# A change to a kernel

A Trainium2 kernel in raw Bass. Each change is traced through the code before it is run; then its result is given, and at the end why.

## The inputs

From the reference program:

~~~python
kernel_name = 'mk_gps_d2_gnn_r16_e8c618'
~~~

The reference program's inputs, by name, type and shape:

~~~text
x: float32 [3125, 256]
src: int32 [100000]
dst: int32 [100000]
edge_type_64: int32 [100000]
edge_weight: float32 [100000]
edge_weight_n2: float32 [100000]
L0_gnn_query_emb: float32 [256]
L0_gnn_Wq: float32 [256, 256]
L0_gnn_bq: float32 [256]
L0_gnn_Wk: float32 [256, 256]
L0_gnn_bk: float32 [256]
L0_gnn_Wv: float32 [256, 256]
L0_gnn_bv: float32 [256]
L0_gnn_rel_w: float32 [64, 64]
L0_gnn_Wo: float32 [256, 256]
L0_gnn_bo: float32 [256]
L0_gnn_gamma: float32 [256]
L0_gnn_beta: float32 [256]
L0_mix_Wq: float32 [4, 256, 256]
L0_mix_Wk: float32 [4, 256, 256]
L0_mix_Wv: float32 [4, 256, 256]
L0_mix_Wo: float32 [4, 256, 256]
L0_mix_bo: float32 [4, 256]
L0_mix_ln1_g: float32 [4, 256]
L0_mix_ln1_b: float32 [4, 256]
L0_mix_W1: float32 [4, 256, 1024]
L0_mix_b1: float32 [4, 1024]
L0_mix_W2: float32 [4, 1024, 256]
L0_mix_b2: float32 [4, 256]
L0_mix_ln2_g: float32 [4, 256]
L0_mix_ln2_b: float32 [4, 256]
L0_ffn_gate_w: float32 [256, 16]
L0_ffn_gate_b: float32 [16]
L0_ffn_w1: float32 [16, 256, 512]
L0_ffn_w2: float32 [16, 256, 512]
L0_ffn_w3: float32 [16, 512, 256]
L1_gnn_gamma: float32 [256]
L1_gnn_beta: float32 [256]
L1_gnn_W_in: float32 [256, 256]
L1_gnn_b_in: float32 [256]
L1_gnn_W_out: float32 [256, 256]
L1_gnn_b_out: float32 [256]
L1_gnn_W_x2i: float32 [512, 512]
L1_gnn_b_x2i: float32 [512]
L1_gnn_W_h2h: float32 [256, 512]
L1_mix_Wqkv: float32 [1536, 256]
L1_mix_Wout: float32 [256, 512]
L1_mix_bout: float32 [256]
L1_ffn_attention_mask: float32 [8, 1, 1, 256]
L1_ffn_wr: float32 [256, 1]
L1_ffn_br: float32 [1]
L1_ffn_w1: float32 [256, 1024]
L1_ffn_b1: float32 [1024]
L1_ffn_w2: float32 [1024, 256]
L1_ffn_b2: float32 [256]
~~~

## The kernel

This version passes the check below. Parts that the changes do not touch are left out, as marked.

~~~python
import struct
import concourse.bass as bass
from concourse import mybir
from contextlib import ExitStack
F32 = mybir.dt.float32
BF16 = mybir.dt.bfloat16
I32 = mybir.dt.int32
ALU = mybir.AluOpType
ACT = mybir.ActivationFunctionType
AX = mybir.AxisListType
ds = bass.ds
N = 3125
D = 256
P = 128
NT = -(-N // P)
TAIL = N - (NT - 1) * P
NU = 4
E = 100000
EP = 125
EC = E // EP
# ... lines 21 to 30 left out
FILL = 16
# ... lines 32 to 38 left out
NP = NT * P
# ... lines 40 to 44 left out
NX, HX, PICK = 16, 512, 2
XT = (PICK * N + NX * (P - 1)) // P
# ... lines 47 to 62 left out
class LinAtt:
# ... lines 64 to 68 left out
        sb = lambda name, shape, dt=F32: k.sb(c, "l_" + name, shape, dt)
# ... lines 70 to 75 left out
        self.row, self.rowT = sb("row", [P, D]), sb("rowT", [P, 2, P])
# ... lines 77 to 105 left out
    def on_dve(self, dve, T, q, u):
        LH, heads = self.LH, self.heads
        wide = lambda x: x.unsqueeze(2).to_broadcast([P, LH, self.LD])
# ... lines 109 to 165 left out
    def finish_dve(self, dve):
        chunks = lambda x: x.rearrange("p (c n) -> p c n", c=2)
        dve.wait_ge(self.s_bd, 1)
        dve.tensor_tensor(self.CD[:, :, :], self.DOT[:, :].rearrange("p (c n) -> p c n", c=self.LC),
                          self.bd[:, :].unsqueeze(1).to_broadcast([P, self.LC, P]), ALU.mult).then_inc(self.s_cd, 1)
# ... lines 171 to 176 left out
        dve.tensor_scalar(self.M2[:, :, :], chunks(self.pt[:, :]), 1.0 / N, None, ALU.mult)
# ... lines 178 to 193 left out
class Kernel:
    def __init__(self, nc, a):
        self.nc, self.a = nc, a
        self.ctx = ExitStack()
        self.sems, self.live = None, []
    def sb(self, ctx, name, shape, dt=F32):
        return ctx.enter_context(self.nc.sbuf_tensor(name, shape, dt))
    def pb(self, ctx, name, shape, dt=F32):
        return ctx.enter_context(self.nc.psum_tensor(name, shape, dt))
    def sem(self, name):
        s = self.sems.enter_context(self.nc.semaphore(name))
        self.live.append(s)
        return s
    def soft_sems(self, name, n):
        return [self.ctx.enter_context(self.nc.semaphore(f"{name}{i}")) for i in range(n)]
    def stage(self, build, *args):
        with ExitStack() as self.sems:
            self.live = []
            build(*args)
            with self.nc.Block() as block:
                @block.gpsimd
                def _(pool):
                    for s in self.live:
                        pool.sem_clear(s)
    def dram(self, name, shape, dt=F32):
        return self.nc.dram_tensor(name, shape, dt, kind="Internal").ap()
    def constants(self):
        nc, c = self.nc, self.ctx
        self.identf = identf = self.sb(c, "identf", [P, P])
        self.identb = identb = self.sb(c, "identb", [P, P], BF16)
        self.ones = ones = self.sb(c, "ones", [P, P])
        self.lower = lower = self.sb(c, "lower", [P, P])
        self.iota_t = iota_t = self.sb(c, "iota_t", [P, P])
        self.eps = eps = self.sb(c, "eps", [P, 1])
        self.zeros = self.sb(c, "zeros", [P, P])
        scratch = ExitStack()
        iota_i = self.sb(scratch, "iota_i", [P, P], I32)
        c_set, c_io = self.sem("c_set"), self.sem("c_io")
        with scratch, nc.Block() as block:
            @block.gpsimd
            def _(pool):
                pool.iota(iota_i[:, :], pattern=[[1, P]], base=0, channel_multiplier=0).then_inc(c_io, 1)
                pool.memset(identf[:, :], 0.0)
                pool.memset(ones[:, :], 1.0)
                pool.memset(eps[:, :], EPS)
                pool.drain()
                pool.affine_select(out=identf[:, :], in_=identf[:, :], compare_op=ALU.not_equal, fill=1.0,
                                   base=0, pattern=[[-1, P]], channel_multiplier=1).then_inc(c_set, 1)
                pool.affine_select(out=lower[:, :], in_=ones[:, :], compare_op=ALU.is_gt, fill=0.0,
                                   base=0, pattern=[[1, P]], channel_multiplier=-1)
            @block.vector
            def _(dve):
                dve.wait_ge(c_io, 1)
                dve.tensor_copy(iota_t[:, :], iota_i[:, :])
                dve.wait_ge(c_set, 1)
                dve.tensor_copy(identb[:, :], identf[:, :])
                dve.memset(self.zeros[:, :], 0.0)
    def finish_stats(self, dve, st, mean, var, n):
        dve.tensor_tensor(mean, st[:, 0:n, 1], st[:, 0:n, 4], ALU.subtract)
        dve.tensor_tensor(var, st[:, 0:n, 2], st[:, 0:n, 5], ALU.add)
        dve.drain()
        dve.tensor_tensor(mean, mean, mean, ALU.mult)
        dve.tensor_scalar(var, var, 1.0 / D, None, ALU.mult)
        dve.drain()
        dve.scalar_tensor_tensor(out=var, in0=mean, scalar=0.25, in1=var, op0=ALU.mult, op1=ALU.add)
        dve.drain()
        dve.tensor_tensor(mean, st[:, 0:n, 1], st[:, 0:n, 4], ALU.add)
        dve.drain()
        return dve.tensor_scalar(mean, mean, 0.5, None, ALU.mult)
    def split3(self, dve, parts, x, rest):
        dve.tensor_copy(parts[0], x)
        dve.drain()
        dve.tensor_tensor(rest, x, parts[0], ALU.subtract)
        dve.drain()
        dve.tensor_copy(parts[1], rest)
        dve.drain()
        dve.tensor_tensor(parts[2], rest, parts[1], ALU.subtract)
    def open_up(self):
        nc, a, XN, RES = self.nc, self.a, self.XN, self.RES
        n = self.sem
        x_in, x_st, x_sd, x_xn, x_set, z_tail = (n(f"x_{x}") for x in ("in", "st", "sd", "xn", "set", "z"))
        s_in, s_pin, s_io, s_cp, s_ior = (n(f"q_{x}") for x in ("in", "pin", "io", "cp", "ior"))
# ... lines 276 to 283 stand in the diff
            X, st = sb("x", [P, NT, D]), sb("stats", [P, NT, 6])
            mean, var, rstd, sq = sb("mean", [P, NT]), sb("var", [P, NT]), sb("rstd", [P, NT]), sb("sq", [P, NT])
            WT, WR = sb("wt", [EP, 2, EC]), sb("wr", [EP, 2, EC])
            CF, CROW = self.CELL, sb("crow", [P, 2, 4 * P])
            DI, SI, TI = sb("di", [P, SW], I32), sb("si", [P, SW], I32), sb("ti", [P, SW], I32)
# ... lines 289 to 297 stand in the diff
            pp = self.pb(c, "q_pp", [P, SW])
            ph, pm = self.pb(c, "q_ph", [P, 512]), self.pb(c, "q_pm", [P, 512])
            parts = [self.REC[:, :, 0:6].rearrange("p e (w j) -> p w e j", j=3)[:, :, :, j] for j in range(3)]
            with nc.Block() as block:
                @block.sync
                def _(sp):
                    sp.wait_ge(z_tail, 1)
                    sp.dma_start(X[:, 0:NT - 1, :], a["x"][0:(NT - 1) * P, :].rearrange("(t p) d -> p t d", p=P)).then_inc(x_in, 16)
                    sp.dma_start(X[0:TAIL, NT - 1, :], a["x"][(NT - 1) * P:N, :]).then_inc(x_in, 16)
                    sp.wait_ge(x_set, 1)
                    self.fill(sp, 0, EARLY)
                    sp.wait_ge(s_cd, 16 * -(-EC // P))
                    sp.wait_ge(s_park, 16)
                @block.gpsimd
                def _(pool):
                    pool.iota(SGI[:, :], pattern=[[0, LOW]], base=0, channel_multiplier=1).then_inc(s_io, 1)
                    pool.iota(FARI[:, :], pattern=[[1, EC]], base=CELLS, channel_multiplier=EC).then_inc(s_io, 1)
                    pool.iota(NKI[:, :], pattern=[[P, NT]], base=0, channel_multiplier=1).then_inc(s_io, 1)
                    pool.iota(PI[:, :], pattern=[[0, 1]], base=0, channel_multiplier=1).then_inc(s_io, 1)
                    pool.iota(CPI[:, :], pattern=[[1, 2]], base=249, channel_multiplier=-2).then_inc(s_io, 1)
                    v = self.bd[:, :].rearrange("p (h d) -> p h d", d=32)
                    pool.affine_select(out=v, in_=self.ones[:, :].rearrange("p (h d) -> p h d", d=32), compare_op=ALU.is_ge, fill=0.0,
                                       base=0, pattern=[[-32, P // 32], [0, 32]], channel_multiplier=1)
                    pool.drain()
# ... lines 322 to 330 stand in the diff
                    dve.memset(self.ZERO[:, :], 0.0).then_inc(x_set, 1)
                    dve.memset(self.blk[:, :], 0)
                    dve.memset(K[:, 0, :], FAR)
                    dve.memset(self.rst[:, :, :], 0.0)
                    dve.wait_ge(s_io, 5)
                    dve.tensor_scalar(CPI[:, :], CPI[:, :], 23, None, ALU.logical_shift_left)
                    for j in range(LOW):
                        dve.tensor_scalar(SGI[:, j:j + 1], SGI[:, j:j + 1], j, 1, ALU.arith_shift_right, ALU.bitwise_and)
                    dve.tensor_copy(self.FARF[:, :], FARI[:, :])
                    dve.drain()
                    dve.tensor_scalar(self.C2[:, :], CPI[:, 0:1].bitcast(F32), 1.5, None, ALU.mult).then_inc(s_cp, 1)
                    dve.tensor_scalar(SG[:, :], SGI[:, :], -2.0, 1.0, ALU.mult, ALU.add)
                    dve.tensor_copy(self.pcol[:, :], PI[:, :])
                    dve.tensor_scalar(NKI[:, :], NKI[:, :], 18, BARE, ALU.logical_shift_left, ALU.bitwise_or)
                    dve.drain()
                    dve.tensor_tensor(SP[:, 1:], SG[:, 0:LOW - 1], SG[:, 1:], ALU.mult)
                    dve.wait_ge(s_in, 48)
                    live = lambda x: x[0:EP, 0:EC]
                    dve.scalar_tensor_tensor(out=CF[:, :], in0=live(SI), scalar=float(NP), in1=live(DI), op0=ALU.mult, op1=ALU.add).then_inc(s_cf, 1)
                    dve.tensor_scalar(live(YI), live(DI), HL - 1, None, ALU.bitwise_and)
                    dve.drain()
                    dve.tensor_copy(dp[:, :], live(YI))
                    dve.drain()
                    dve.tensor_scalar(live(YI), live(DI), 6, None, ALU.arith_shift_right)
                    dve.drain()
                    dve.tensor_copy(dt[:, :], live(YI))
                    dve.drain()
# ... lines 358 to 373 stand in the diff
                            dve.tensor_tensor(sq[:, :], rstd[:, :], rstd[:, :], ALU.mult)
                            dve.drain()
                            dve.scalar_tensor_tensor(out=self.rst[:, :, 2], in0=var[:, :], scalar=float(D), in1=sq[:, :], op0=ALU.mult, op1=ALU.mult)
# ... lines 377 to 386 stand in the diff
                    dve.tensor_scalar(live(DI), live(DI), 18, 1 << 30, ALU.logical_shift_left, ALU.bitwise_or)
# ... lines 388 to 394 stand in the diff
                    dve.tensor_tensor(K[0:EP, 0, 0:EC].bitcast(I32), live(DI), live(TI), ALU.bitwise_or)
                    dve.wait_ge(s_hd, 1)
                    dve.tensor_copy(AI[:, :], pm[:, 0:NT])
                    dve.tensor_scalar(EF[:, :], pm[:, 0:NT], 0.5, float(ROW), ALU.is_lt, ALU.mult)
                    dve.drain()
                    dve.tensor_scalar(AI[:, :], AI[:, :], ROW - 1, None, ALU.bitwise_and)
                    dve.tensor_scalar(EF[:, NT - 1:], EF[:, NT - 1:], self.lower[:, TAIL:TAIL + 1], None, ALU.mult)
                    dve.drain()
                    dve.tensor_scalar(AF[:, :], AI[:, :], -1.0, float(ROW), ALU.mult, ALU.add)
                    dve.drain()
                    dve.tensor_copy(AI[:, :], AF[:, :])
                    dve.drain()
                    dve.tensor_scalar(AI[:, :], AI[:, :], ROW - 1, None, ALU.bitwise_and)
                    dve.drain()
                    dve.tensor_tensor(AF[:, :], AI[:, :], EF[:, :], ALU.add)
                    dve.drain()
                    dve.tensor_tensor(MN[:, :, :], self.iota_t[:, 0:ROW].unsqueeze(1).to_broadcast([P, NT, ROW]), AF[:, :].unsqueeze(2).to_broadcast([P, NT, ROW]), ALU.is_lt)
                    more = K[:, 0, EC:EC + NT * ROW].rearrange("p (t j) -> p t j", j=ROW)
                    dve.drain()
                    dve.copy_predicated(more, MN[:, :, :], NKI[:, :].bitcast(F32).unsqueeze(2).to_broadcast([P, NT, ROW]))
                    dve.drain()
                @block.scalar
                def _(act):
                    for dst, x in ((DI, "dst"), (SI, "src"), (TI, "edge_type_64")):
                        act.dma_start(dst[0:EP, 0:EC], a[x].rearrange("(p e) -> p e", p=EP)).then_inc(s_in, 16)
                    for w, x in enumerate(("edge_weight", "edge_weight_n2")):
                        act.dma_start(WT[:, w, :], a[x].rearrange("(p e) -> p e", p=EP)).then_inc(s_pin, 16)
                    act.activation(ior[:, :, :], self.iota_t[0:EP, 0:HL].unsqueeze(2).to_broadcast([EP, HL, HC]), ACT.Copy).then_inc(s_ior, 1)
                    act.wait_ge(s_cp, 1)
                    act.activation(self.REC[:, :, 6:7], CPI[:, 0:1].bitcast(F32).unsqueeze(1).to_broadcast([EP, EC, 1]), ACT.Copy)
                    self.load_front(act, 0)
                    self.load_back(act, 0)
                    act.wait_ge(s_pin, 32)
                    act.activation(parts[0], WT[:, :, :], ACT.Copy).then_inc(s_p0, 1)
                    for h in range(2):
                        act.wait_ge(s_ct, h + 1)
                        whole = min(4, EC // P - 4 * h)
                        cells = lambda x: x.rearrange("p (q n) -> p q n", n=P)[:, 0:whole, 0:EP]
                        last = act.activation(cells(CROW[:, h, :]), cells(pp[:, h * 512:h * 512 + 512]), ACT.Copy)
                        if whole < 4:
                            rest = slice(whole * P, whole * P + EP)
                            last = act.activation(CROW[0:EC % P, h, rest], pp[0:EC % P, h * 512:h * 512 + 512][:, rest], ACT.Copy)
                        last.then_inc(s_cr, 1)
                        act.wait_ge(s_cr, h + 1)
                        for q in range(4 * h, min(4 * h + 4, -(-EC // P))):
                            rows = min(P, EC - q * P)
                            act.dma_start(self.cell_tab[q * P:q * P + rows, :], CROW[0:rows, h, (q % 4) * P:(q % 4) * P + EP]).then_inc(s_cd, 16)
                    act.wait_ge(x_st, 1)
                    act.activation(rstd[:, :], var[:, :], ACT.Sqrt, bias=self.eps[:, :]).then_inc(x_sd, 1)
                    act.wait_ge(x_xn, NT)
                    act.dma_start(self.xn_tab.rearrange("(t p) d -> p t d", p=P), XN[:, :, :]).then_inc(s_park, 16)
                    act.activation(RES[:, :, :], XN[:, :, :], ACT.Copy)
                    act.wait_ge(s_w1, 1)
                    act.activation(parts[1], WR[:, :, :], ACT.Copy).then_inc(s_p1, 1)
                @block.tensor
                def _(pe):
                    pe.wait_ge(s_cf, 1)
                    for q in range(-(-EC // P)):
                        rows = min(P, EC - q * P)
                        last = pe.transpose(pp[0:rows, q * P:q * P + EP], CF[:, q * P:q * P + rows], self.identf[0:EP, 0:EP])
                        if q == 3:
                            last.then_inc(s_ct, 1)
                    last.then_inc(s_ct, 1)
# ... lines 458 to 469 stand in the diff
        return [1 << j for j in reversed(range(max(k - TOP, 0)))]
    def compare(self, dve, g, m):
        old, new = self.KEYS[:, g % 2, :], self.KEYS[:, 1 - g % 2, :]
        low = lambda x: x.rearrange("p (n t m) -> p n t m", t=2, m=m)[:, :, 0, :]
        high = lambda x: x.rearrange("p (n t m) -> p n t m", t=2, m=m)[:, :, 1, :]
        dve.tensor_tensor(low(new), low(old), high(old), ALU.min)
        dve.tensor_tensor(high(new), low(old), high(old), ALU.max).then_inc(self.s_cx, 1)
        dve.drain()
    def flip(self, dve, g, k):
        key = self.KEYS[:, g % 2, :]
        if k == 1:
            x = key.rearrange("p (n t m) -> p n t m", t=2, m=2)[:, :, 1, :]
            dve.tensor_scalar(x, x, -1.0, None, ALU.mult)
        elif k < TOP:
            x = key.rearrange("p (n q m) -> p n q m", q=4, m=1 << (k - 1))[:, :, 1:3, :]
            dve.tensor_scalar(x, x, -1.0, None, ALU.mult)
        elif k == TOP:
            dve.tensor_scalar(key[:, 0:SW // 2], key[:, 0:SW // 2], self.SG[:, 0:1], None, ALU.mult)
            dve.tensor_scalar(key[:, SW // 2:], key[:, SW // 2:], self.SG[:, 0:1], -1.0, ALU.mult, ALU.mult)
        elif k <= TOP + LOW:
            by = self.SP[:, k - TOP:k - TOP + 1] if k < TOP + LOW else self.SG[:, LOW - 1:LOW]
            dve.tensor_scalar(key, key, by, None, ALU.mult).then_inc(self.s_flip, 1)
        dve.drain()
    def sort_on_dve(self, dve):
        g, halves = 0, 0
        self.flip(dve, 0, 1)
        for k in range(1, TOP + LOW + 1):
            if k > TOP:
                yield
                yield
                halves += 2
                dve.wait_ge(self.s_ka, halves)
                for m in self.across(k):
                    self.compare(dve, g, m)
                    g += 1
                    yield
                yield
                yield
                halves += 2
                dve.wait_ge(self.s_ka, halves)
            for m in self.within(k):
                self.compare(dve, g, m)
                g += 1
                if m == 1:
                    self.flip(dve, g, k + 1)
                yield
    def turn_half(self, pe, g, halves):
        need(pe, self.s_ka, halves)
        for b in range(4):
            cols = slice((halves % 2 * 4 + b) * P, (halves % 2 * 4 + b + 1) * P)
            last = pe.transpose(self.turned[:, b * P:(b + 1) * P], self.KEYS[:, g % 2, cols], self.identf[:, :])
        last.then_inc(self.s_tk, 1)
    def sort_on_pe(self, pe):
        g, halves = 0, 0
        for k in range(1, TOP + LOW + 1):
            if k > TOP:
                pe.wait_ge(self.s_flip, k - TOP)
                for _ in range(2):
                    self.turn_half(pe, g, halves)
                    halves += 1
                    yield
                for m in self.across(k):
                    g += 1
                    yield
                pe.wait_ge(self.s_cx, g)
                for _ in range(2):
                    self.turn_half(pe, g, halves)
                    halves += 1
                    yield
            for m in self.within(k):
                g += 1
                yield
    def back_half(self, act, g, halves):
        act.wait_ge(self.s_tk, halves + 1)
        act.activation(self.KEYS[:, g % 2, halves % 2 * (SW // 2):(halves % 2 + 1) * (SW // 2)], self.turned, ACT.Copy).then_inc(self.s_ka, 1)
    def sort_on_act(self, act):
        g, halves = 0, 0
        for k in range(1, TOP + LOW + 1):
            if k > TOP:
                for _ in range(2):
                    self.back_half(act, g, halves)
                    halves += 1
# ... lines 552 to 555 left out
                for _ in range(2):
                    self.back_half(act, g, halves)
                    halves += 1
# ... lines 559 to 562 left out
    def order_rows(self):
# ... lines 564 to 568 left out
        with ExitStack() as c:
# ... lines 570 to 578 left out
            with nc.Block() as block:
# ... lines 580 to 594 left out
                def _(dve):
# ... lines 596 to 614 left out
                    halves = lambda x: x.rearrange("p (f c) -> p f c", f=2)
                    dve.tensor_tensor(halves(LW[:, :]), halves(first), BI[:, :].unsqueeze(2).to_broadcast([P, 2, P]), ALU.subtract)
                    dve.drain()
                    dve.tensor_copy(LB[:, :], LW[:, :])
                    dve.tensor_copy(TF[:, :], halves(LW[:, :])[:, :, 0])
# ... lines 620 to 623 left out
                    dve.tensor_scalar(VB[:, :], SIDX[:, :, :].rearrange("r p b -> r (p b)"), N - 0.5, -BIG, ALU.is_gt, ALU.mult)
# ... lines 625 to 649 left out
    def place_pairs(self, pool, count):
        for _ in range(count):
            if self.placed < EC:
# ... lines 653 to 667 left out
    def fill(self, eng, first, end):
        rows = NP // FILL
        for b in range(first, end):
            table, done = self.pairs[b // FILL], self.s_zero[b // FILL]
            part = table[b % FILL * rows * NP:(b % FILL + 1) * rows * NP, :].rearrange("(p d) c -> p (d c)", p=P).rearrange("p (k z) -> p k z", z=NZ)
            eng.dma_start(part, self.ZERO[:, :].unsqueeze(1).to_broadcast([P, 2 * rows * NP // P // NZ, NZ])).then_inc(done, 16)
# ... lines 674 to 756 left out
    def att_rows(self, keep):
# ... lines 758 to 760 left out
        s_set, s_rel, s_oh, s_q, s_k, s_sc, s_d, s_ex, s_va, s_vw, s_a, s_ev = (n(f"a_{x}") for x in (
# ... lines 762 to 767 left out
        with ExitStack() as c:
# ... lines 769 to 784 left out
            with nc.Block() as block:
                @block.sync
                def _(sp):
                    for half in range(2):
                        sp.dma_start(relf[half * NREL:(half + 1) * NREL, :], a["L0_gnn_rel_w"]).then_inc(s_rel, 16)
                    def step(i, u):
                        on, t, r = tile(i, u, 0, UB, RB)
                        if on and r % HB2 == 0:
                            h = t // HB2 % AHEAD
                            need(sp, s_oh, t // HB2 - AHEAD + 1)
# ... lines 795 to 804 left out
                def _(pool):
                    for t in range(RB):
# ... lines 807 to 811 left out
                        for j in range(ROW):
                            pool.indirect_dma_start(KV[t % UB][:, j, :], None, self.kv_tab, bass.IndirectOffsetOnAxis(self.SIDX[:, t * ROW + j:t * ROW + j + 1], 0),
                                                    bounds_check=N - 1, oob_is_err=False).then_inc(s_got[t % UB], 16)
                @block.vector
                def _(dve):
# ... lines 817 to 825 left out
                    for half in range(2):
                        part = slice(half * NREL, (half + 1) * NREL)
# ... lines 828 to 830 left out
                    def onehots(q):
# ... lines 832 to 834 left out
                        for w, here in enumerate((self.pcol, pc2)):
                            dve.tensor_scalar(ohT[:, h, w, :, :], dlb[:, g, :, :], here[:, :], None, ALU.is_equal)
                        dve.tensor_scalar(otT[:, h, :, :], tyb[:, g, :, :], pc64[:, :], None, ALU.is_equal).then_inc(s_oh, 1)
# ... lines 838 to 840 left out
                    for q in range(RB // 2 + 1):
# ... lines 842 to 844 left out
                        for t in both if on else ():
                            dve.wait_ge(s_q, t + 1)
                            dve.wait_ge(s_got[t % UB], 16 * ROW * (t // UB + 1))
                            dve.tensor_tensor(byhead(t1[:, t % 2, :, :]), byhead(KV[t % UB][:, :, 0:D]), rel[t % NQ].unsqueeze(2).to_broadcast(deep), ALU.add)
                        for t in range(2 * q - 2, 2 * q) if q else ():
                            v = t % NV
                            dve.wait_ge(s_ex, q)
                            dve.tensor_tensor(VW[:, v, 0:HV, :, 0:HD], KV[t % UB][:, 0:HV, D:].rearrange("p j (h d) -> p j h d", h=HEADS),
                                              VW[:, v, 0:HV, :, HD:].to_broadcast([P, HV, HEADS, HD]), ALU.mult).then_inc(s_vw, 1)
                        if on:
                            dve.drain()
                            for t in both:
                                dve.tensor_tensor(t1[:, t % 2, :, :], t1[:, t % 2, :, :], pq[t % NQ][:, 0:D].unsqueeze(1).to_broadcast([P, ROW, D]), ALU.mult).then_inc(s_k, 1)
# ... lines 858 to 863 left out
                            dve.tensor_tensor(x, x, self.VB[:, ds(2 * q * ROW, 2 * ROW)].rearrange("p (x j) -> p x j", x=2).unsqueeze(3).to_broadcast([P, 2, ROW, HEADS]), ALU.add)
# ... lines 865 to 867 left out
                            dve.tensor_tensor(x, x, top.unsqueeze(2).to_broadcast([P, 2, ROW, HEADS]), ALU.subtract).then_inc(s_d, 1)
# ... lines 869 to 887 left out
                def _(pe):
# ... lines 889 to 891 left out
                    def step(i, u):
# ... lines 893 to 895 left out
                        if on:
                            b, h, g = t % NQ, t // HB2 % NH, t % HB2
                            if g == 0:
                                pe.wait_ge(s_oh, t // HB2 + 1)
# ... lines 900 to 922 left out
    def tail_bias(self, dve, g):
        these = self.RES[:, g * self.GT:(g + 1) * self.GT, :]
        dve.tensor_tensor(these, these, self.fbrow.unsqueeze(1).to_broadcast([P, self.GT, D]), ALU.add)
# ... lines 926 to 996 left out
    def att_nodes(self):
# ... lines 998 to 1002 left out
        s_oh, s_sc, s_pv, s_acc = (n(f"n_{x}") for x in ("oh", "sc", "pv", "acc"))
# ... lines 1004 to 1007 left out
        with ExitStack() as c:
# ... lines 1009 to 1035 left out
            dirs = (slice(None), slice(None, None, -1))
            with nc.Block() as block:
# ... lines 1038 to 1059 left out
                def _(dve):
# ... lines 1061 to 1092 left out
                    dve.tensor_copy(ends[:, 2:4, 1:], ends[:, 2:4, 0:1].to_broadcast([P, 2, HEADS - 1]))
# ... lines 1094 to 1125 left out
                    def step(i, u):
# ... lines 1127 to 1129 left out
                        if on:
                            need(dve, s_pv, t - (UB - 1))
                            dve.tensor_scalar(oh[:, r % UB, :], self.iota_t[:, 0:P], self.DLC[:, at(t)], None, ALU.is_equal).then_inc(s_oh, 1)
# ... lines 1133 to 1173 left out
                def _(pe):
# ... lines 1175 to 1207 left out
                    def step(i, u):
                        on, t, r = tile(i, u, 1, 2 * UB, RB)
                        if on:
                            pe.wait_ge(s_oh, t + 1)
# ... lines 1212 to 1219 left out
    def att_out(self):
# ... lines 1221 to 1228 left out
        with ExitStack() as c:
# ... lines 1230 to 1234 left out
            row, alt, rowT = sb("rows", [P, 2, D]), sb("alt", [P, 2, D]), sb("rowT", [P, 2, 2, P])
# ... lines 1236 to 1239 left out
            with nc.Block() as block:
                @block.sync
                def _(sp):
# ... lines 1243 to 1245 left out
                    for g in range(NT // 5):
                        part = slice(g * 5, g * 5 + 5)
# ... lines 1248 to 1250 left out
                    sp.dma_start(X[0:TAIL, NT - 1, :], a["x"][(NT - 1) * P:N, :]).then_inc(s_x, 16)
# ... lines 1252 to 1261 left out
                def _(dve):
                    dve.memset(X[:, NT - 1, :], 0.0).then_inc(s_x, 1)
                    dve.tensor_scalar(none[:, :, :], total, 0.0, None, ALU.is_equal)
# ... lines 1265 to 1268 left out
                    def step(i, u):
                        on, t, r = tile(i, u, 0, NU, NT)
                        if on:
# ... lines 1272 to 1275 left out
                            dve.tensor_tensor(heads(alt[:, b, :]), heads(VS[:, at(t), :].squeeze(1)), none[:, at(t), :].squeeze(1).unsqueeze(2).to_broadcast([P, HEADS, HD]), ALU.mult)
# ... lines 1277 to 1342 left out
    def load_front(self, eng, layer):
# ... lines 1344 to 1346 left out
        for j, x in enumerate(("ln1_g", "ln1_b")):
            eng.dma_start(self.cols[:, 2 * j:2 * j + 2], w(x).rearrange("(c p) -> p c", p=P)).then_inc(self.s_front, 16)
        eng.dma_start(self.brow[:, 0, :], w("bo").partition_broadcast(P)).then_inc(self.s_front, 16)
    def load_back(self, eng, layer):
        w = lambda x: self.a["L0_mix_" + x][at(layer), :].squeeze(0)
        for first, size, x in ((4, 2, "ln2_g"), (6, 2, "ln2_b"), (8, 8, "b1")):
            eng.dma_start(self.cols[:, first:first + size], w(x).rearrange("(c p) -> p c", p=P)).then_inc(self.s_back, 16)
        eng.dma_start(self.brow[:, 1, :], w("b2").partition_broadcast(P)).then_inc(self.s_back, 16)
        eng.dma_start(self.Wo[:, :, :], self.a["L0_mix_Wo"][at(layer), :, :].squeeze(0).rearrange("(c p) f -> p c f", p=P)).then_inc(self.s_back, 16)
    def mix0(self):
# ... lines 1357 to 1364 left out
        S = {x: n("m_" + x) for x in names}
        S0 = dict(zip(("pc0", "pc1", "pwf"), self.soft_sems("m_first", 3)))
        s = lambda x: S0[x] if x in S0 else S[x]
        with ExitStack() as c:
# ... lines 1369 to 1371 left out
            g1, b1, g2, b2, bf = (self.cols[:, x:x + k] for x, k in ((0, 2), (2, 2), (4, 2), (6, 2), (8, FC)))
            mean, rstd = sb("mean", [P, NT]), sb("rstd", [P, NT])
            row, rowT = sb("rows", [P, 2, D]), sb("rowT", [P, 2, 2, P])
# ... lines 1375 to 1387 left out
            crow, same, place = sb("crow", [EP, 2, MT, EP]), sb("same", [EP, 2, 2, MT, EP], BF16), sb("place", [EP, 2, MT])
# ... lines 1389 to 1392 left out
            met = [banks[b][0:EP, 0:8 * MT].rearrange("p (e j) -> p e j", j=8) for b in (6, 7)]
# ... lines 1394 to 1398 left out
            for layer in range(LAYERS):
# ... lines 1400 to 1410 left out
                def load_cells(eng, m):
                    need(eng, s("dE"), m - 1)
                    eng.dma_start(crow[:, m % 2, :, :], self.cell_tab[edges(m), :].partition_broadcast(EP)).then_inc(cell(m), 16)
                def compare_cells(dve, m):
                    dve.wait_ge(cell(m), 16 * (m // 2) + 16)
                    need(dve, s("dP"), m - 1)
                    dve.tensor_tensor(same[:, m % 2, 0, :, :], crow[:, m % 2, :, :], self.CELL[:, edges(m)].unsqueeze(2).to_broadcast([EP, MT, EP]), ALU.is_equal)
                    twins = lambda x: x.rearrange("p (q w) n -> p q w n", w=2)
                    for w in range(2):
                        other = self.CELL[:, edges(m)].rearrange("p (q w) -> p q w", w=2)[:, :, 1 - w]
                        last = dve.tensor_tensor(twins(same[:, m % 2, 1, :, :])[:, :, w, :], twins(crow[:, m % 2, :, :])[:, :, w, :], other.unsqueeze(2).to_broadcast([EP, MT // 2, EP]), ALU.is_equal)
# ... lines 1422 to 1444 left out
                with nc.Block() as block:
# ... lines 1446 to 1481 left out
                    def _(dve):
# ... lines 1483 to 1489 left out
                        def step(i, u):
# ... lines 1491 to 1498 left out
                            if on:
                                dve.wait_ge(s("mm"), t + 1)
                                dve.tensor_copy(VX[:, at(t), :, 0:P], pv[r % 2].rearrange("p (c n) -> p c n", c=2)).then_inc(s("v"), 1)
                                rows = slice(0, TAIL if isinstance(t, int) and t == NT - 1 else P)
                                need(dve, s("cm"), t)
                                dve.wait_ge(s("qk"), t + 1)
                                dve.tensor_tensor(CM[rows, :], CM[rows, :], QK[rows, at(t), D:], ALU.max).then_inc(s("cm"), 1)
                                dve.tensor_tensor(H[:, at(t), :], H[:, at(t), :], brow[:, 0, :].unsqueeze(1), ALU.add)
# ... lines 1507 to 1536 left out
                        def step(i, u):
# ... lines 1538 to 1550 left out
                            if on0:
                                dve.tensor_tensor(mh(QD[:, b0, :]), mh(QK[:, at(t0), 0:D].squeeze(1)), qm[:, b0, :].unsqueeze(2).to_broadcast([P, MH, MD]), ALU.subtract).then_inc(s("qd"), 1)
                            dve.drain()
                            if on:
                                dve.tensor_tensor(mh(QE[:, b, :]), mh(QE[:, b, :]), qs[:, b, :].unsqueeze(2).to_broadcast([P, MH, MD]), ALU.mult).then_inc(s("qr"), 1)
# ... lines 1556 to 1569 left out
                        def rows(g):
# ... lines 1571 to 1576 left out
                            dve.tensor_tensor(these, these, brow[:, 1, :].unsqueeze(1).to_broadcast([P, GT, D]), ALU.add)
                            dve.drain()
                        rows(0)
                        for g in range(NG + 1):
# ... lines 1581 to 1592 left out
                            if g + 1 < NG:
                                rows(g + 1)
# ... lines 1595 to 1659 left out
                    def _(pe):
# ... lines 1661 to 1690 left out
                        def step(i, u):
                            on, t, r = tile(i, u, 0, NU, NT)
                            if on:
                                pe.wait_ge(s("ek"), t + 1)
                                first, final = isinstance(t, int) and t == 0, isinstance(t, int) and t == NT - 1
                                rows = slice(0, TAIL if final else P)
                                for ch in range(2):
                                    last = pe.matmul(pcx[ch], EK[rows, r % 2, ch * P:(ch + 1) * P], VX[rows, at(t), ch, :], start=first, stop=final)
# ... lines 1699 to 1774 left out
    def route(self, ctx, xs_tab):
# ... lines 1776 to 1780 left out
        s_in, s_st, s_sd, s_xn, s_tr, s_tt, s_mm, s_lg, s_d, s_e, s_oh, s_pf, s_z, s_slot, s_turn = (n(f"r_{x}") for x in (
            "in", "st", "sd", "xn", "tr", "tt", "mm", "lg", "d", "e", "oh", "pf", "z", "slot", "turn"))
        s_sc = self.soft_sems("r_sc", NU)
        with ExitStack() as c:
# ... lines 1785 to 1799 left out
            wide = lambda x: x.unsqueeze(2).to_broadcast([P, NT, NX])
            iota_e = self.iota_t[:, 0:NX].unsqueeze(1).to_broadcast([P, NT, NX])
            with nc.Block() as block:
# ... lines 1803 to 1810 left out
                def _(dve):
# ... lines 1812 to 1822 left out
                    for m, oh in ((m1, OH1), (m2, OH2)):
# ... lines 1824 to 1831 left out
                        dve.tensor_tensor(oh[:, :, :], iota_e, wide(ix[:, :]), ALU.is_equal)
# ... lines 1833 to 1838 left out
                    dve.tensor_tensor(OH[:, :, :], OH1[:, :, :], OH2[:, :, :], ALU.add).then_inc(s_oh, 1)
# ... lines 1840 to 1872 left out
                    dve.tensor_tensor(TMP[:, :, :], TMP[:, :, :], tb[:, :].unsqueeze(1).to_broadcast([P, NT, NX]), ALU.add)
# ... lines 1874 to 1895 left out
                def _(pe):
# ... lines 1897 to 1914 left out
                    pe.wait_ge(s_oh, 1)
# ... lines 1916 to 1918 left out
                def _(pool):
# ... lines 1920 to 1922 left out
                    def step(i, u):
                        on, t, r = tile(i, u, 0, NU, NT)
                        if on:
                            rows = TAIL if isinstance(t, int) and t == NT - 1 else P
                            need(pool, s_sc[r], i * 32)
                            for j in range(2):
                                pool.sem_inc(s_turn, 1)
                                pool.indirect_dma_start(xs_tab, bass.IndirectOffsetOnAxis(SLOT[0:rows, t, j:j + 1], 0), XN[0:rows, t, :], None).then_inc(s_sc[r], 16)
# ... lines 1931 to 1934 left out
    def experts(self, xs_tab, ys_tab):
        nc, a, XTILE = self.nc, self.a, self.XTILE
        n = self.sem
        HC = HX // P
# ... lines 1939 to 1942 left out
        with ExitStack() as c:
# ... lines 1944 to 1946 left out
            W1, W2, W3 = sb("W1", [P, XU, 2, HX]), sb("W2", [P, XU, 2, HX]), sb("W3", [P, XU, HC, D])
            sl, hid, hidT, ys = sb("sl", [P, 2, HX]), sb("hid", [P, 2, HX]), sb("hidT", [P, 2, HC, P]), sb("ys", [P, 2, D])
            pt = pb("pt", [P, 2, P])
            ph1, ph2 = [pb(f"ph1{b}", [P, HX]) for b in range(2)], [pb(f"ph2{b}", [P, HX]) for b in range(2)]
            pht = pb("pht", [P, HC, P])
            py = [pb(f"py{b}", [P, D]) for b in range(2)]
            with nc.Block() as block:
# ... lines 1954 to 2017 left out
                def _(pe):
                    def step(i, u):
# ... lines 2020 to 2026 left out
                        if on:
# ... lines 2028 to 2031 left out
                            for W, ph in ((W1, ph1), (W2, ph2)):
                                for ch in range(2):
                                    last = pe.matmul(ph[b][:, :], xT[:, b, ch, :], W[:, r, ch, :], start=ch == 0, stop=ch == 1)
                            last.then_inc(s_h, 1)
                        on, t, r = tile(i, u, 2, XU, XT)
                        if on:
                            pe.wait_ge(s_hid, t + 1)
                            need(pe, s_ht, t)
                            for f in range(HC):
# ... lines 2041 to 2043 left out
                        if on:
# ... lines 2045 to 2048 left out
                            for f in range(HC):
                                last = pe.matmul(py[b][:, :], hidT[:, b, f, :], W3[:, r, f, :], start=f == 0, stop=f == HC - 1)
# ... lines 2051 to 2084 left out
    def batch_norm(self, HB, FIO):
# ... lines 2086 to 2091 left out
        with ExitStack() as c:
# ... lines 2093 to 2101 left out
            with nc.Block() as block:
# ... lines 2103 to 2115 left out
                def _(pool):
                    self.place_pairs(pool, EC - self.placed)
# ... lines 2118 to 2121 left out
                def _(dve):
                    self.norm_rows(dve, rmean[:, :], rstd[:, :], s_st, s_rt, s_xn)
                    dve.wait_ge(s_sum, 1)
                    dve.tensor_scalar(mean[:, :], psum[:, :], 1.0 / N, None, ALU.mult)
# ... lines 2126 to 2144 left out
                def _(act):
# ... lines 2146 to 2151 left out
                    act.activation(var[:, :], pvar[:, :], ACT.Sqrt, scale=1.0 / N, bias=self.eps[:, :]).then_inc(s_sd, 1)
# ... lines 2153 to 2160 left out
                def _(pe):
                    for t in range(NT):
                        rows = slice(0, TAIL if t == NT - 1 else P)
                        pe.wait_ge(s_xn, t + 1)
                        last = pe.matmul(psum[:, :], self.ones[rows, :], XN[rows, t, :], start=t == 0, stop=t == NT - 1)
                    last.then_inc(s_sum, 1)
                    def step(i, u):
                        on, t, r = tile(i, u, 0, NU, NT)
                        if on:
                            first, final = isinstance(t, int) and t == 0, isinstance(t, int) and t == NT - 1
                            rows = slice(0, TAIL if final else P)
                            pe.wait_ge(s_sqr, t + 1)
                            last = pe.matmul(pvar[:, :], self.ones[rows, :], sq[rows, r % 2, :], start=first, stop=final)
# ... lines 2174 to 2196 left out
    def load_strip(self, sp, t, place):
        PC = 2 * NP // 4
# ... lines 2199 to 2203 left out
    def add_tables(self, pool, t, j, place):
        PC = 2 * NP // 4
        strip = place[:, :, :].rearrange("p t d -> p (t d)")
        pool.wait_ge(self.s_whole[0 if place is self.RES else 1], j * 16 + 16)
        for q in range(4):
            cols = slice(q * PC, (q + 1) * PC)
            pool.wait_ge(self.s_part[q % 2], t * 32 + (q // 2 * 16 + 16))
            pool.tensor_tensor(strip[:, cols], strip[:, cols], self.PART[:, q % 2, :], ALU.add).then_inc(self.s_sum, 1)
# ... lines 2212 to 2317 left out
    def gates(self, HB, FIO, AIN):
# ... lines 2319 to 2322 left out
        with ExitStack() as c:
# ... lines 2324 to 2330 left out
            pm = [pb(f"pm{b}", [P, D]) for b in range(2)]
            with nc.Block() as block:
# ... lines 2333 to 2347 left out
                def _(dve):
                    for t in range(NT + 1):
# ... lines 2350 to 2353 left out
                        if t:
# ... lines 2355 to 2357 left out
                            dve.tensor_tensor(RES[:, e, :], RES[:, e, :], pm[b][:, :], ALU.add)
# ... lines 2359 to 2383 left out
                def _(pe):
                    ones, ident = self.ones[0:1, :], self.identf[:, :]
                    for t in range(NT + 1):
# ... lines 2387 to 2398 left out
                        if t:
# ... lines 2400 to 2406 left out
                            pe.matmul(pm[b][:, :], ones, bo[:, :], start=True, stop=False)
                            for ch in range(2):
                                last = pe.matmul(pm[b][:, :], rowT[:, b, 2 + ch, :], self.M2[:, ch, :], start=False, stop=ch == 1)
# ... lines 2410 to 2415 left out
    def last_ffn(self, w_tab, out):
# ... lines 2417 to 2419 left out
        KEEP = max(1, N // 2) - 1
# ... lines 2421 to 2424 left out
        with ExitStack() as c:
# ... lines 2426 to 2440 left out
            with nc.Block() as block:
                @block.sync
                def _(sp):
# ... lines 2444 to 2457 left out
                    sp.dma_start(out[(NT - 1) * P:N, :], RES[0:TAIL, NT - 1, :]).then_inc(s_out, 16)
                    sp.wait_ge(s_out, 16 * (NG + 1))
                @block.vector
                def _(dve):
# ... lines 2462 to 2494 left out
                    dve.tensor_scalar(cand[:, :], G[:, :], gs[:, :], None, ALU.is_equal).then_inc(s_cd, 1)
# ... lines 2496 to 2578 left out
    def run(self, out):
# ... lines 2580 to 2582 left out
        self.pairs, self.cell_tab = [self.dram(f"pairs{h}", [CELLS + E, 2]) for h in range(2)], self.dram("cell_tab", [EC, EP])
# ... lines 2584 to 2589 left out
        RECS = self.sb(table, "REC", [P, EC, 8], BF16)
        self.REC, self.FARC = RECS[0:EP, :, :], self.sb(table, "FARC", [EP, EC])
# ... lines 2592 to 2595 left out
        with ExitStack() as rows:
            self.KEYS = self.sb(rows, "KEYS", [P, 2, SW])
            self.SIDX, self.VB = (self.KEYS[:, j, 0:RB * ROW] for j in range(2))
            self.SIDX = self.SIDX.bitcast(I32)
            self.DLC, self.NDR = self.sb(rows, "DLC", [P, RB]), self.sb(rows, "NDR", [P, SW // ROW])
            self.MASK = self.sb(rows, "MASK", [P, 2, RB])
            self.blk, self.pcol = self.sb(rows, "blk", [1, RB + 2 * UB], I32), self.sb(rows, "pcol", [P, 1])
            with ExitStack() as cells:
                self.CELL, self.FARF, self.C2 = self.sb(cells, "CELL", [EP, EC]), self.sb(cells, "FARF", [EP, EC]), self.sb(cells, "C2", [EP, 1])
                self.ZERO = self.sb(cells, "ZERO", [P, NZ])
                self.Wqkv, self.Wo = self.sb(cells, "Wqkv", [P, 2, 3 * D]), self.sb(cells, "Wo", [P, 2, D])
                self.cols, self.brow = self.sb(cells, "cols", [P, 16]), self.sb(cells, "brow", [P, 2, D])
# ... lines 2608 to 2642 left out
def kernel(**inputs):
# ... lines 2644 to 2651 left out
    out = nc.dram_tensor("out_0_dram", (N, D), F32, kind="ExternalOutput").ap()
# ... lines 2653 to 2655 left out
~~~

## The check

Each version is built for the chip and then run in the instruction-level simulator with its race detector on. The run must end, and the outputs must be finite and agree with the reference within bounds. A version can fail by a data race, a semaphore race, a deadlock, NaN or inf, wrong values, a read of memory that it has not written, or a refusal by the build. The simulator fills memory that was never written with NaN and refuses most reads of bytes that still belong to an earlier tile.

## Change 1, to the kernel above

~~~diff
--- before.py
+++ after.py
@@ -276,8 +276,8 @@
         s_oh, s_hs, s_cnt, s_hd = (n(f"q_{x}") for x in ("oh", "hs", "cnt", "hd"))
         s_p0, s_w1, s_p1 = (n(f"q_{x}") for x in ("p0", "w1", "p1"))
         s_cf, s_ct, s_cr, s_cd, s_park, s_rec = (n(f"q_{x}") for x in ("cf", "ct", "cr", "cd", "park", "rec"))
-        HC, HL, HH = 50, 64, N // 64 + 1
-        NB = EC // HC
+        HC, HL, HH = 40, 64, N // 64 + 1
+        NB = EC // (2 * HC)
         K, SG, SP = self.KEYS, self.SG, self.SP
         with ExitStack() as c:
             sb = lambda name, shape, dt=F32: self.sb(c, "q_" + name, shape, dt)
@@ -289,9 +289,9 @@
             SGI = sb("sgi", [P, LOW], I32)
             FARI, CPI = sb("fari", [EP, EC], I32), sb("cpi", [EP, 2], I32)
             YI = sb("yi", [P, SW], I32)
-            ohp, oht, ior = sb("ohp", [EP, 2, HL, HC], BF16), sb("oht", [EP, 2, HH, HC], BF16), sb("ior", [EP, HL, HC], BF16)
+            ohp, oht, ior = sb("ohp", [EP, 2, 2, HL, HC], BF16), sb("oht", [EP, 2, 2, HH, HC], BF16), sb("ior", [EP, HL, HC], BF16)
             dp, dt = sb("dp", [EP, EC], BF16), sb("dt", [EP, EC], BF16)
-            CNT, UP = sb("cnt", [HL, 2 * NT]), sb("up", [HL, P])
+            CNT, SWAP = sb("cnt", [P, 2 * NT, 2]), sb("swap", [P, P])
             NKI, PI = sb("nki", [P, NT], I32), sb("pi", [P, 1], I32)
             AI, AF, EF = sb("ai", [P, NT], I32), sb("af", [P, NT]), sb("ef", [P, NT])
             MN = sb("mn", [P, NT, ROW], I32)
@@ -322,9 +322,9 @@
                     pool.affine_select(out=v, in_=v, compare_op=ALU.is_ge, fill=0.0,
                                        base=31, pattern=[[32, P // 32], [0, 32]], channel_multiplier=-1)
                     pool.memset(self.REC[:, :, 7:8], 2.0 ** 121)
-                    pool.memset(UP[:, 0:HL], 0.0)
-                    pool.tensor_copy(UP[:, HL:], self.identf[0:HL, 0:HL])
-                    pool.memset(CNT[:, HH:], 0.0).then_inc(s_rec, 1)
+                    for w in range(2):
+                        pool.tensor_copy(SWAP[:, w * HL:w * HL + HL], self.identf[:, HL - w * HL:P - w * HL])
+                    pool.memset(CNT[:, HH:, :], 0.0).then_inc(s_rec, 1)
                 @block.vector
                 def _(dve):
                     dve.memset(X[:, NT - 1, :], 0.0).then_inc(z_tail, 1)
@@ -358,16 +358,17 @@
                     dve.wait_ge(s_ior, 1)
                     for b in range(NB):
                         need(dve, s_hs, b - 1)
-                        cols = slice(b * HC, b * HC + HC)
-                        dve.tensor_tensor(ohp[:, b % 2, :, :], dp[:, cols].unsqueeze(1).to_broadcast([EP, HL, HC]), ior[:, :, :], ALU.is_equal)
-                        dve.tensor_tensor(oht[:, b % 2, :, :], dt[:, cols].unsqueeze(1).to_broadcast([EP, HH, HC]), ior[:, 0:HH, :], ALU.is_equal).then_inc(s_oh, 1)
-                        if b == 1:
+                        cols = slice(b * 2 * HC, b * 2 * HC + 2 * HC)
+                        low, high = (x[:, cols].rearrange("p (j e) -> p j e", j=2) for x in (dp, dt))
+                        dve.tensor_tensor(ohp[:, b % 2, :, :, :], low.unsqueeze(2).to_broadcast([EP, 2, HL, HC]), ior[:, :, :].unsqueeze(1).to_broadcast([EP, 2, HL, HC]), ALU.is_equal)
+                        dve.tensor_tensor(oht[:, b % 2, :, :, :], high.unsqueeze(2).to_broadcast([EP, 2, HH, HC]), ior[:, 0:HH, :].unsqueeze(1).to_broadcast([EP, 2, HH, HC]), ALU.is_equal).then_inc(s_oh, 1)
+                        if b == 2:
                             dve.wait_ge(x_in, 32)
                             with dve.Fori(0, NT) as t:
                                 dve.bn_stats(st[:, at(t), :], X[:, at(t), :])
                             dve.drain()
                             self.finish_stats(dve, st, mean[:, :], var[:, :], NT).then_inc(x_st, 1)
-                        elif b == 2:
+                        elif b == 3:
                             dve.wait_ge(x_sd, 1)
                             dve.reciprocal(rstd[:, :], rstd[:, :])
                             dve.drain()
@@ -377,10 +378,10 @@
                             with dve.Fori(0, NT) as t:
                                 dve.tensor_scalar(XN[:, at(t), :], X[:, at(t), :], mean[:, at(t)], rstd[:, at(t)],
                                                   ALU.subtract, ALU.mult).then_inc(x_xn, 1)
-                        elif b == 8:
+                        elif b == 5:
                             dve.wait_ge(s_p0, 1)
                             dve.tensor_tensor(WR[:, :, :], WT[:, :, :], parts[0], ALU.subtract).then_inc(s_w1, 1)
-                        elif b == 10:
+                        elif b == 7:
                             dve.wait_ge(s_p1, 1)
                             dve.tensor_tensor(parts[2], WR[:, :, :], parts[1], ALU.subtract)
                     dve.tensor_tensor(self.FARC[:, :], CF[:, :], self.FARF[:, :], ALU.subtract)
@@ -388,7 +389,7 @@
                     dve.tensor_scalar(live(SI), live(SI), 6, None, ALU.logical_shift_left)
                     dve.wait_ge(s_rec, 1)
                     dve.wait_ge(s_hs, NB)
-                    dve.tensor_copy(CNT[:, 0:HH], ph[0:HL, 0:HH]).then_inc(s_cnt, 1)
+                    dve.tensor_copy(CNT[:, 0:HH, :], ph[:, 0:2 * HH].rearrange("p (j h) -> p h j", j=2)).then_inc(s_cnt, 1)
                     dve.drain()
                     dve.tensor_tensor(live(DI), live(DI), live(SI), ALU.bitwise_or)
                     dve.drain()
@@ -458,12 +459,16 @@
                     for b in range(NB):
                         pe.wait_ge(s_oh, b + 1)
                         for e in range(HC):
-                            last = pe.matmul(ph[0:HL, 0:HH], ohp[:, b % 2, :, e], oht[:, b % 2, :, e], start=b == 0 and e == 0, stop=b == NB - 1 and e == HC - 1)
+                            last = pe.matmul(ph[:, 0:2 * HH], ohp[:, b % 2, :, :, e].rearrange("p j q -> p (j q)"), oht[:, b % 2, :, :, e].rearrange("p j q -> p (j q)"),
+                                             start=b == 0 and e == 0, stop=b == NB - 1 and e == HC - 1)
                         last.then_inc(s_hs, 1)
                     pe.wait_ge(s_cnt, 1)
-                    halves = CNT[:, :].rearrange("p (t w) -> p w t", w=2)
-                    pe.matmul(pm[:, 0:NT], self.identf[0:HL, :], halves[:, 0, :], start=True, stop=False)
-                    pe.matmul(pm[:, 0:NT], UP[:, :], halves[:, 1, :], start=False, stop=True).then_inc(s_hd, 1)
+                    halves = CNT[:, :, :].rearrange("p (t w) j -> p w j t", w=2)
+                    for w in range(2):
+                        for j in range(2):
+                            rows = slice(j * HL, j * HL + HL)
+                            last = pe.matmul(pm[:, 0:NT], (self.identf if w == j else SWAP)[rows, :], halves[rows, w, j, :], start=w + j == 0, stop=w + j == 2)
+                    last.then_inc(s_hd, 1)
     def within(self, k):
         return [1 << j for j in reversed(range(min(k, TOP)))]
     def across(self, k):
~~~

### Trace

1. Hunks in order.
- HC goes 50→40, and NB becomes EC // (2*HC).
- `ohp` and `oht` gain a pair axis. `CNT` becomes [P, 2*NT, 2]. `UP` is replaced by `SWAP` [P, P].
- Pool fills `SWAP` with two copies and clears `CNT[:, HH:, :]`, then increments `s_rec`.
- The DVE loop builds pairs, and its side work moves from b = 1, 2, 8, 10 to 2, 3, 5, 7.
- The copy of `ph` takes 128 rows and 98 columns.
- PE makes 128x98 products in bank `ph`, then four products into `pm` in place of two.

2. Sizes. HL = 64 and HH = 3125 // 64 + 1 = 49. NB = 800 // 80 = 10, and 10 * 80 = 800, so every edge column is used. b=0 takes columns 0..79, b=5 takes 400..479, b=9 takes 720..799. Inside a slice j=0 is the first 40 and j=1 the next 40. `ior` is [EP, 64, 40], written by ACT before `s_ior`, and matches the new HC.

3. Are the DVE operands legal? `low.unsqueeze(2)` is [125, 2, 64, 40] with steps 40, 0, 1. `ior` with `unsqueeze(1)` has steps 0, 40, 1. The output is contiguous. That is a partition dim plus three free dims, which the three 3-D patterns of a two-tensor instruction can carry. `high` has 49 in place of 64, and `ior[:, 0:HH, :]` agrees. All operands start at partition 0, in one quadrant.

4. Does the double buffer hold? `need(dve, s_hs, b - 1)`: b=0 and b=1 find fresh halves. b=2 needs s_hs of 1, so PE is done with batch 0. b=9 needs 8, so batch 7 in half 1 is finished. PE waits `s_oh` of b+1, and the increment is on the second DVE write. It is on the same queue after the first, as the DVE completes in order.

5. The histogram matmul. `ohp[:, b % 2, :, :, e]` has steps j 2560 and q 40. 64 * 40 = 2560, so "(j q)" merges to 128 columns of step 40. In `oht` the steps are 1960 and 40, and 49 * 40 = 1960, giving 98 columns. K = 125, M = 128, N = 98: 392 bytes of one bank. Start is set at b=0, e=0 only and stop at b=9, e=39. Row block j with column block j' counts pairs of low digits from edge group j with high digits from group j'. Only j = j' is a real count, so do later reads keep to those blocks?

6. The copy. `ph[:, 0:2 * HH].rearrange("p (j h) -> p h j", j=2)` puts column j*49+h into CNT[:, h, j], for h 0..48. All 128 rows were written by the matmul, and `dve.wait_ge(s_hs, NB)` is met at 10. CNT[:, 49, :] comes from Pool, and DVE has waited `s_rec` before it raises `s_cnt`, so PE sees it too. Every CNT byte has a writer.

7. The fold. `halves` is [P, w, j, t] with h = 2t + w, and the products read `halves[rows, w, j, :]` with rows j*64..j*64+63: diagonal blocks only, so the cross blocks of step 5 are dropped. Node 64h + low belongs at tile t, partition 64w + low.
- w=0, j=0 uses identf rows 0..63: partition low, right.
- w=0, j=1 uses SWAP rows 64..127. `SWAP[:, 0:64]` = identf[:, 64:128], one where row = col + 64, so row 64+low goes to low, right.
- w=1, j=0: SWAP[:, 64:128] = identf[:, 0:64], so row low goes to 64+low.
- w=1, j=1 is identity at 64+low.

Start is set when w+j == 0, the first; stop when w+j == 2, the last. The first has M = 128 and writes 25 columns on all partitions, so the rest accumulate on set bits. The counts are small integers in fp32.

8. Who writes SWAP before PE reads it? The two Pool copies precede the memset carrying `s_rec`. Each core's later share follows its earlier one. Core k copies its own partitions, from `identf` finished in an earlier block. Completion of the last memset means all eight cores passed the copies, and the chain s_rec, s_cnt reaches PE.

9. Row tiles. The products alternate rows 0..63 and 64..127, all into `pm[:, 0:NT]`, one bank, with no wait between. The Trainium skill's PSUM page says different row tiles of TensorE must not write one bank at the same time, that software must order them, and that measured collisions occur from 4 fp32 columns up. Here there are 25 columns. The old pair both sat at rows 0..63, so this exposure is new. MATMULs complete in program order, but starts can overlap when the row groups differ, which is exactly the hazard on silicon. No printed line separates (0,0) from (0,1). Whether the simulator's detector treats two in-order writes of one engine as conflicting is not shown; the Trainium skill does not say. The sums themselves come out right in issue order. This one stays open.

10. Cyclic waits from the moved branches? At b=2 DVE waits `x_in` of 32, given by sync after `z_tail`, which comes at the start of DVE. It then raises `x_st`. ACT reaches `act.wait_ge(x_st, 1)` after its two `s_ct` waits, which PE meets from its transposes before any histogram work, and after `s_pin`. ACT raises `x_sd`, and DVE at b=3 passes. `x_xn` reaches 25 in b=3. At b=5 `s_p0` was raised early. DVE raises `s_w1`, ACT then writes parts[1] and raises `s_p1`, and b=7 passes. With NB = 10 every branch is reached. PE only stalls on `s_oh` meanwhile. No cycle.

11. Space. `ohp` 12800→20480, `oht` 9800→15680, `ior` 6400→5120, `CNT` 200→400, UP and SWAP both 512. Growth is 12480 bytes per partition. Large visible tensors: X, XN and RES 76800, REC 12800, WT and WR 12800, one-hots with ior 41280, integer rows 16384 if SW is 1024, KEYS 8192, weights and rows about 10000, FARC, CELL, FARF and FARI 12800. With the smaller ones this is near 208000 of about 212,800 before ZERO, whose NZ is left out along with other tables. The total cannot be formed. The margin may be thin, a second open point.

12. PSUM banks are unchanged: `pp`, `ph` and `pm` keep their shapes, and `ph` is copied only after its last matmul. `pm` is read after `s_hd`, carried by the fourth product.

13. Weighing. The arithmetic, buffers and waits hold. The riskiest new access is the second product into `pm` from rows 64..127. The closing support is only PE program order, which is enough for the value but not for the silicon rule on row tiles. Space is the lesser risk. The forecast leans to a pass, with a PSUM conflict as the main alternative.

Verdict before the run: it passes the check (chance of passing: 60 in 100).

### Result

The version failed with a data race.

~~~text
PsumBankConflict: PSUM bank conflict (core 0): PE WRITE(q_pm) and the earlier PE WRITE(q_pm) both use PSUM bank 3, partitions 0-31, and nothing orders them: the earlier instruction is PE instruction #408 and engine PE is only synchronized with PE instructions through #407. PSUM collision: two Tensor Engine matmuls from different row tiles (stationary operands at SBUF partitions 0 and 64, tiling mode 64x128) write the same PSUM bank quadrant (partitions 0-127 and 0-127) without ordering. The PE array runs different row tiles of one tiling mode concurrently; on trn2 this is NRT error 1004 (PSUM_COLLISION) at 4 or more fp32 columns per matmul and silently wrong sums at 1-2 columns.
Prior Instruction I-753 :  PE Matmult wait:S[q_cnt]>=1 out=[dt.float32@q_pm_set:[[512, 128], [1, 25]]] in=[dt.float32@q_cnt_set:[[100, 64], [4, 25]], dt.float32@identf_set:[[128, 64], [1, 128]]] start_tensor_calc=True stop_tensor_calc=False tile_size=(64, 128) tile_position=(0, 0) 
Current Instruction I-754 :  PE Matmult out=[dt.float32@q_pm_set:[[512, 128], [1, 25]]] in=[dt.float32@q_cnt_set+6401:[[100, 64], [4, 25]], dt.float32@q_swap_set+8192:[[128, 64], [1, 128]]] start_tensor_calc=False stop_tensor_calc=False tile_size=(64, 128) tile_position=(64, 0) 
~~~

## Trying a fix

Step 9 found it: I-753 (`w=0`, `j=0`, tile position (0, 0)) and I-754 (`w=0`, `j=1`, tile position (64, 0)) both write `q_pm` in bank 3, 25 columns, unordered. A completion wait must separate the row tiles. Putting `j` outermost leaves one change of row tile.

~~~diff
--- before.py
+++ after.py
@@ -395,5 +395,5 @@
                     dve.drain()
                     dve.tensor_tensor(K[0:EP, 0, 0:EC].bitcast(I32), live(DI), live(TI), ALU.bitwise_or)
-                    dve.wait_ge(s_hd, 1)
+                    dve.wait_ge(s_hd, 2)
                     dve.tensor_copy(AI[:, :], pm[:, 0:NT])
                     dve.tensor_scalar(EF[:, :], pm[:, 0:NT], 0.5, float(ROW), ALU.is_lt, ALU.mult)
@@ -465,9 +465,10 @@
                     pe.wait_ge(s_cnt, 1)
                     halves = CNT[:, :, :].rearrange("p (t w) j -> p w j t", w=2)
-                    for w in range(2):
-                        for j in range(2):
+                    for j in range(2):
+                        need(pe, s_hd, j)
+                        for w in range(2):
                             rows = slice(j * HL, j * HL + HL)
                             last = pe.matmul(pm[:, 0:NT], (self.identf if w == j else SWAP)[rows, :], halves[rows, w, j, :], start=w + j == 0, stop=w + j == 2)
-                    last.then_inc(s_hd, 1)
+                        last.then_inc(s_hd, 1)
     def within(self, k):
         return [1 << j for j in reversed(range(min(k, TOP)))]
~~~

The two products from rows 0..63 now finish before PE passes `s_hd` of 1 and starts those from rows 64..127. Start stays on the first product and stop on the fourth. DVE reads `pm` only at `s_hd` of 2. PE's wait counts its own earlier increment, so no cycle arises, and no memory is added. The remaining risk is a later fault that the stop at I-754 hid, such as a wrong count, which steps 5 to 7 make unlikely. Chance of passing: 90 in 100.

The patched version passed the check.

The run confirms that the wait on `s_hd` between the two row tiles removes the conflict and that the outputs agree; the patched version was not run on a chip. The patch cures the fault. The definition of `need` stands in left-out lines; the patch takes `need(pe, s_hd, 1)` as a wait for at least 1 and `need(pe, s_hd, 0)` as no hindrance, which the passing run agrees with. It gives up only the overlap of the two row tiles. "A completion wait must separate the row tiles" is too strong: sums in separate banks, or products that all contract over one row tile, would also do.

## Why change 1 failed

The rule that decides is the one step 9 quotes from the Trainium skill's page on PSUM: software has to order writes of different row tiles to one bank. Completion in program order does not keep them apart in time. Before the change both products contracted over rows 0 to 63, one row tile, so queue order was enough. A chip would be harmed, as the width is above the 4 columns from which that page measured error 1004.

The trace in hindsight. Step 9 found the exact pair, the one bank, the columns and the missing wait. It then left the matter open over "Whether the simulator's detector treats two in-order writes of one engine as conflicting". The rule it had just cited is against exactly such a pair, and the check fails a version for a data race, so the finding should have decided the forecast.

Its remark that the sums "come out right in issue order", and step 13's claim that program order "is enough for the value", have no support: the page reports silently wrong sums at 1 or 2 columns and an error from 4. Step 13's "The arithmetic, buffers and waits hold" is false for the waits, as the one between the row tiles is missing.

Step 11's listed items add to 191056 bytes; "near 208000" was never summed. The failing version got past the build to this report, so it fits, and the patched version adds no tensor.

To carry over. When a change gives TensorE products of one tiling mode whose stationary operands lie in different row tiles, such as those that start at partitions 0 and 64, check whether they write the same PSUM bank and quadrants with no wait or explicit drain between them; program order on TensorE does not make that safe.
